# A change to a kernel

A Trainium2 kernel in raw Bass. Each change is traced through the code before it is run; then its result is given, and at the end why.

## The kernel

This version passes the check below. Parts that the changes do not touch are left out, as marked.

~~~python
from contextlib import ExitStack
import concourse.bass as bass
from concourse import mybir
F32 = mybir.dt.float32
F16 = mybir.dt.float16
BF16 = mybir.dt.bfloat16
I32 = mybir.dt.int32
U32 = mybir.dt.uint32
ALU = mybir.AluOpType
ACT = mybir.ActivationFunctionType
AX = mybir.AxisListType
P = 128
EPS = 1e-5
A_GUARD = 1e-8
WSCALE = 256.0
MAGIC = float(0x5F3759DF)
SQUARINGS = 6
def gru_moe_block(nc, x, wz, bz, wh, bh, ln_g, ln_b, abel_w, abel_b, gate_w, gate_b,
                  w1, b1, w2, b2, gens, mix_w, mix_b, out):
    B, T, D = x.shape
    E, _, DF = w1.shape
    NROT = gens.shape[0]
    assert D == P and T % P == 0 and DF % P == 0
    TOK = B * T
    NT = TOK // P
    CT = 4
    NCH = NT // CT
    CW = CT * P
# ... lines 29 to 48 stand in the diff
            return ctx.enter_context(nc.sbuf_tensor(name, shape, dt))
        def sem(name):
            return ctx.enter_context(nc.semaphore(name))
        bank = [ctx.enter_context(nc.psum_tensor(f"bank{i}", [P, 512], F32)) for i in range(8)]
        ident = sb("ident", [P, P])
# ... lines 54 to 57 left out
        ones_h = sb("ones_h", [2, P], F16)
        pair_no = sb("pair_no", [P, NP])
        pad_base = sb("pad_base", [P, NP])
        lo_tab = sb("lo_tab", [P, NP])
        hi_tab = sb("hi_tab", [P, NP])
# ... lines 63 to 69 stand in the diff
        bz_c = sb("bz_c", [P, 1])
        bh_c = sb("bh_c", [P, 1])
        g_c = sb("g_c", [P, 1])
        beta_c = sb("beta_c", [P, 2])
# ... lines 74 to 77 left out
        w1_n = sb("w1_n", [P, E, DF])
        b1_n = sb("b1_n", [E * FB, P])
        w2_n = sb("w2_n", [P, E * FB, P])
# ... lines 81 to 88 left out
        aw_hi = sb("aw_hi", [P, P], F16)
        aw_lo = sb("aw_lo", [P, P], F16)
        ab_hl = sb("ab_hl", [2, P], F16)
        ab_s = sb("ab_s", [2, P])
        ab_h = sb("ab_h", [2, P], F16)
        ab_l = sb("ab_l", [2, P])
        w1_hi = sb("w1_hi", [P, E, DF], F16)
# ... lines 96 to 103 stand in the diff
        b2_s = sb("b2_s", [2, E * P])
        b2_h = sb("b2_h", [2, E * P], F16)
        b2_l = sb("b2_l", [2, E * P])
        b2_hl = sb("b2_hl", [2, E * P], F16)
        mix_b_all = sb("mix_b_all", [P, 2 * P + 1])
# ... lines 109 to 121 left out
        rot = sb("rot", [P, P])
        st0 = sb("st0", [P, NT, 6])
        mv0 = sb("mv0", [P, NT, 2])
        nw0 = sb("nw0", [P, 4, NT])
        shift0 = sb("shift0", [P, NT])
# ... lines 127 to 140 left out
        rows = [sb(f"rows{i}", [P, CT, ROW]) for i in range(RB)]
# ... lines 142 to 153 left out
        pair = sb("pair", [P, CT])
        hot = sb("hot", [P, CT, NP], BF16)
        hsum = sb("hsum", [P, NP])
        carry = sb("carry", [P, NP], BF16)
# ... lines 158 to 185 stand in the diff
        w1_in = sem("w1_in")
        w2_in = sem("w2_in")
        x_in = [sem(f"x_in{i}") for i in range(NX)]
        spare_in = sem("spare_in")
# ... lines 190 to 196 left out
        w2t_copied = sem("w2t_copied")
        w2r_psum = sem("w2r_psum")
        w2r_copied = sem("w2r_copied")
        w2_hi_done = sem("w2_hi_done")
        w2_ready = sem("w2_ready")
# ... lines 202 to 238 left out
        scattered = [sem(f"scattered{i}") for i in range(RB)]
        pads_in = sem("pads_in")
        counts_psum = sem("counts_psum")
        pads_ready = sem("pads_ready")
# ... lines 243 to 245 left out
        row_in = [sem(f"row_in{i}") for i in range(RB)]
        x_psum = sem("x_psum")
        xhi_ready = sem("xhi_ready")
        xlo_ready = sem("xlo_ready")
        up_psum = [sem(f"up_psum{k}") for k in range(2)]
        h_ready = [sem(f"h_ready{k}") for k in range(2)]
        hhi_done = [sem(f"hhi_done{k}") for k in range(2)]
        hlo_ready = [sem(f"hlo_ready{k}") for k in range(2)]
        down_psum = [sem(f"down_psum{k}") for k in range(2)]
        abel_psum = sem("abel_psum")
        abel_ready = sem("abel_ready")
        ylo_done = sem("ylo_done")
        nonabel_ready = sem("nonabel_ready")
        dot_ready = sem("dot_ready")
        tg_ready = sem("tg_ready")
        diff_ready = sem("diff_ready")
        base_ready = sem("base_ready")
        part_done = sem("part_done")
        gate_done = sem("gate_done")
        fin_ready = sem("fin_ready")
        tok_ready = sem("tok_ready")
        stored = [sem(f"stored{i}") for i in range(2)]
        block = ctx.enter_context(nc.Block())
        def after(eng, s, n):
            if not isinstance(n, int) or n > 0:
                eng.wait_ge(s, n)
# ... lines 272 to 284 left out
        def load_experts(eng, table, group):
            table.clear()
            _, v = nc.values_load_multi_w_load_instructions(
                plan_e[:, bass.ds(group, 1), :].rearrange("p a n -> p (a n)"), engines=[eng], min_val=0, max_val=E - 1,
                skip_runtime_bounds_check_because="the plan's experts come from lo_tab and hi_tab")
# ... lines 290 to 294 left out
        def rsqrt(dve, tab, s, base_count, first_src_done):
            v, y, t, u = (tab[:, k, :] for k in range(4))
            n = [0]
            def link(ins):
                n[0] += 1
                ins.then_inc(s, 1)
                return n[0]
# ... lines 302 to 304 left out
            link(nc.vector.tensor_scalar(t.bitcast(I32), v.bitcast(I32), 1, None, ALU.logical_shift_right))
            wait()
            link(nc.vector.tensor_scalar(y.bitcast(I32), t.bitcast(I32), -1.0, MAGIC, ALU.mult, ALU.add))
            for _ in range(3):
                wait()
                link(nc.vector.tensor_tensor(t, y, y, ALU.mult))
                wait()
                link(nc.vector.scalar_tensor_tensor(u, t, -0.5, v, ALU.mult, ALU.mult))
                wait()
                link(nc.vector.scalar_tensor_tensor(y, u, 1.5, y, ALU.add, ALU.mult))
            assert n[0] == NEWTON
# ... lines 316 to 319 left out
        CONSTS = 19 + 2 * NP
# ... lines 321 to 325 left out
        def _(sp):
            for dst, src in ((wz_n[:], wz), (wh_n[:], wh), (bz_c[:], bz.rearrange("(p a) -> p a", a=1)),
                             (bh_c[:], bh.rearrange("(p a) -> p a", a=1))):
                sp.dma_start(dst, src).then_inc(attn_in, 16)
            sp.dma_start(a_1[:].rearrange("p (g d) -> p g d", g=NROT), gens.rearrange("g p d -> p g d")).then_inc(gens_in, 16)
            for c in range(NX):
                sp.dma_start(x_all[:, c * XT:(c + 1) * XT, :], x_tiles[:, c * XT:(c + 1) * XT, :]).then_inc(x_in[c], 16)
# ... lines 333 to 340 left out
                (mix_r[:, 2 * P:2 * P + 1], mix_b.rearrange("(a n) -> a n", a=1)),
            ):
                sp.dma_start(dst, src).then_inc(small_in, 16)
            sp.dma_start(w1_n[:], w1.rearrange("e d f -> d e f")).then_inc(w1_in, 16)
# ... lines 345 to 352 stand in the diff
            sp.wait_ge(pads_in, 16 * NP)
            def step(j, half, par, quarter, slot):
                if known(j, 0) is not None and j >= NS:
# ... lines 356 to 362 stand in the diff
            n = [0]
            def done(ins):
                n[0] += 1
                ins.then_inc(consts, 1)
            done(pool.memset(ident[:], 0.0))
# ... lines 368 to 370 left out
            done(pool.memset(ones_f[:], 1.0))
            done(pool.memset(ones_h[:], 1.0))
            done(pool.memset(row_sel[:], 0.0))
            done(pool.memset(zero_row[:], 0.0))
# ... lines 375 to 381 stand in the diff
                                    base=0, pattern=[[-1, P]], channel_multiplier=1))
            done(pool.affine_select(out=tri[:], in_=tri[:], compare_op=ALU.is_gt, fill=0.0,
                                    base=0, pattern=[[1, P]], channel_multiplier=-1))
            done(pool.affine_select(out=row_sel[:], in_=row_sel[:], compare_op=ALU.not_equal, fill=1.0,
# ... lines 386 to 392 stand in the diff
                done(pool.memset(lo_tab[:, k:k + 1], float(a)))
                done(pool.memset(hi_tab[:, k:k + 1], float(b)))
            assert n[0] == CONSTS
            def step(i, half, par, quarter, slot):
                ii = known(i, 0)
                if ii is None or ii < NCH:
                    pool.wait_ge(h_copied, i + 1)
                    after(pool, y2_ready, i)
                    pool.tensor_tensor(x1[:].rearrange("p t d -> p (t d)"), h_row[:],
                                       x_all[:, bass.ds(i * CT, CT), :].rearrange("p t d -> p (t d)"),
                                       ALU.add).then_inc(x1_ready, 1)
                if ii is None or ii >= 2:
                    wait_apart(pool, (pos_ready, i - 1))
                    s = (slot - 2) % RB
                    for t in range(CT):
                        pool.indirect_dma_start(
# ... lines 409 to 441 stand in the diff
            def done(ins):
                n[0] += 1
                ins.then_inc(prep_act, 1)
            act.wait_ge(attn_in, 64)
            done(act.activation(nbz[:], bz_c[:], ACT.Gelu))
            act.wait_ge(prep_act, 1)
            done(act.mul(nbz[:], bz_c[:], -0.5))
            act.wait_ge(prep_pe, 1)
            done(act.copy(wzh_t[:].rearrange("p a b -> p (a b)"), bank[0][:, 0:2 * P]))
            act.wait_ge(prep_pe, 2)
            done(act.copy(a_1t[:], bank[1][:, 0:RG]))
            act.wait_ge(prep_pe, 3)
            done(act.copy(a_2[:], bank[1][:, 0:RG]))
            done(act.copy(a_2t[:], bank[2][:, 0:RG]))
            act.wait_ge(prep_pe, 4)
            done(act.copy(a_3[:], bank[3][:, 0:RG]))
            done(act.mul(a_4t[:], bank[4][:, 0:RG], 1.0 / 24.0))
            act.wait_ge(prep_pe, 5)
            done(act.copy(em[0][:], bank[1][:, 0:RG]))
            act.wait_ge(prep_pe, 6)
            done(act.copy(emt[0][:], bank[2][:, 0:RG]))
            for k in range(SQUARINGS):
                act.wait_ge(prep_pe, 7 + k)
                done(act.copy(em[(k + 1) % 2][:], bank[1][:, 0:RG]))
                done(act.copy(emt[(k + 1) % 2][:], bank[2][:, 0:RG]))
            act.wait_ge(prep_pe, 7 + SQUARINGS)
            done(act.copy(f_s[:].rearrange("p a b -> p (a b)"), bank[1][:, 0:2 * P]))
            act.wait_ge(prep_pe, 8 + SQUARINGS)
            done(act.copy(rot[:], bank[2][:, 0:P]))
            assert n[0] == 12 + 2 * SQUARINGS
            act.wait_ge(prep_pe, PE_PREP)
            done(act.copy(gb_all[:], bank[7][:, 0:E]))
            assert n[0] == ACT_PREP
            act.wait_ge(stat0, STAT0)
            def normalize(i, par):
                after(act, xt_psum, i - 1)
                for t in range(CT):
                    c = i * CT + t
                    ins = act.activation(xn[par][:, t, :], x_all[:, bass.ds(c, 1), :].rearrange("p a d -> p (a d)"),
                                         ACT.Identity, bias=shift0[:, bass.ds(c, 1)], scale=nw0[:, 1, bass.ds(c, 1)])
                ins.then_inc(xn_ready, 1)
            def front(i):
                act.wait_ge(xt_psum, i + 1)
                after(act, v_psum, i)
                act.copy(x_t[:], bank[0][:]).then_inc(xt_ready, 1)
                act.wait_ge(u_psum, i + 1)
                after(act, ab_done, 2 * i)
                act.activation(tneg[:], bank[1][:], ACT.Tanh, bias=nbz[:], scale=-0.5).then_inc(tneg_ready, 1)
                act.wait_ge(v_psum, i + 1)
                act.activation(hcand[:], bank[2][:], ACT.Identity, bias=bh_c[:]).then_inc(hcand_ready, 1)
# ... lines 492 to 494 left out
            def step(i, half, par, quarter, slot):
                ii = known(i, 0)
                if ii is None or ii < NCH - 1:
                    front(i + 1)
                if ii is None or ii < NCH - 2:
                    normalize(i + 2, par)
                if ii is None or ii >= 2:
                    act.wait_ge(gap_ready, i - 1)
                    after(act, pos_ready, i - 2)
                    act.activation(th[:], gaps[:], ACT.Tanh).then_inc(th_ready, 1)
                if ii is None or 1 <= ii <= NCH:
                    act.wait_ge(y2t_psum, i)
                    after(act, lg_psum, i - 1)
                    act.copy(y2_t[:], bank[4][:]).then_inc(y2t_ready, 1)
                if ii is None or ii < NCH:
                    act.wait_ge(h_psum, i + 1)
                    after(act, x1_ready, i)
                    act.copy(h_row[:], bank[3][:]).then_inc(h_copied, 1)
            walk(act, step, NCH, RB)
            act.wait_ge(bt_psum, 1)
            act.copy(b1_t[:], bank[5][:, 0:E * FB])
            for k in range(2):
                ins = act.copy(b2_t[:, :, k], bank[5][:, 64:64 + E])
            ins.then_inc(bt_copied, 1)
            act.wait_ge(bias_psum, 1)
            act.mul(ab_s[:], bank[5][0:2, 0:P], WSCALE)
            for k in range(2):
                act.mul(b2_s[:, k * 512:(k + 1) * 512], bank[6 + k][0:2, :], WSCALE)
            act.copy(mix_b_all[:], bank[2][:, 0:2 * P + 1]).then_inc(bias_copied, 1)
            act.wait_ge(bias_copied, 1)
            act.mul(mixb_h[:], mix_b_all[:, 2 * P:2 * P + 1], 0.5).then_inc(bias_copied, 1)
            act.wait_ge(bias_copied, 2)
            for e in range(E):
# ... lines 528 to 538 stand in the diff
            experts = {}
            def tile(j, half, par, quarter, slot):
                jj = known(j, 0)
                if slot == 0 and (jj is None or jj < NS):
# ... lines 543 to 558 stand in the diff
                    act.wait_ge(dot_ready, j - 1)
# ... lines 560 to 577 stand in the diff
            n = [0]
            def done(ins):
                n[0] += 1
                ins.then_inc(prep_pe, 1)
            def mm(o, lhs, rhs, start=True, stop=True):
                return pe.matmul(o, lhs, rhs, start=start, stop=stop)
            def g(t, k):
                return t[:, k * P:(k + 1) * P]
            pe.wait_ge(consts, CONSTS)
            pe.wait_ge(attn_in, 64)
            pe.transpose(bank[0][:, 0:P], wz_n[:], ident[:])
            done(pe.transpose(bank[0][:, P:2 * P], wh_n[:], ident[:]))
            pe.wait_ge(prep_dve, 1)
            for k in range(NROT):
                ins = pe.transpose(g(bank[1], k), g(a_1, k), ident[:])
# ... lines 593 to 605 left out
            for k in range(NROT):
                mm(g(bank[1], k), g(a_4t, k), g(q_s, k), stop=False)
                ins = mm(g(bank[1], k), ident[:], g(p_s, k), start=False)
            done(ins)
            pe.wait_ge(prep_act, 9)
            for k in range(NROT):
                ins = pe.transpose(g(bank[2], k), g(em[0], k), ident[:])
# ... lines 613 to 625 left out
            mm(g(bank[1], 0), ident[:], g(e, 0), start=False, stop=False)
            mm(g(bank[1], 0), ident[:], g(e, 1), start=False)
            mm(g(bank[1], 1), g(e, 1), g(et, 0), stop=False)
            mm(g(bank[1], 1), ident[:], g(et, 0), start=False, stop=False)
            done(mm(g(bank[1], 1), ident[:], g(et, 1), start=False))
# ... lines 631 to 653 left out
            def step(i, half, par, quarter, slot):
# ... lines 655 to 672 left out
                if b:
                    pe.wait_ge(y2_ready, i)
                    after(pe, y2t_ready, i - 1)
                    for t in range(CT):
                        ins = pe.transpose(g(bank[4], t), rows[(slot - 1) % RB][:, t, 0:P], ident[:])
                    ins.then_inc(y2t_psum, 1)
                if a:
                    pe.wait_ge(scan_done, i + 1)
                    after(pe, h_copied, i)
                    for t in range(CT):
                        ins = pe.transpose(g(bank[3], t), g(hseq[par], t), ident[:])
                    ins.then_inc(h_psum, 1)
                if b:
                    pe.wait_ge(y2t_ready, i)
                    after(pe, lg_copied, i - 1)
# ... lines 688 to 690 left out
            walk(pe, step, NCH, RB)
            pe.wait_ge(carry_ready, NCH)
            pe.wait_ge(rank_done, NCH)
            mm(bank[7][:, 0:NP], ones_b[:], carry[:]).then_inc(counts_psum, 1)
            pe.transpose(bank[5][:, 0:E * FB], b1_n[:], ident[0:E * FB, 0:E * FB])
            pe.transpose(bank[5][:, 64:64 + E], b2_n[:], ident[0:E, 0:E]).then_inc(bt_psum, 1)
            pe.wait_ge(plan_step, PLAN)
            for q in range(3):
                ins = pe.transpose(bank[6][0:1, q * P:(q + 1) * P], plan_f[:, q:q + 1], ident[:])
# ... lines 700 to 703 left out
            for ex in range(E):
                mm(bank[6 + ex // 4][0:2, (ex % 4) * P:(ex % 4 + 1) * P], b2_t[:, ex, :], rot[:])
            for ex in range(E):
                for f in range(FB):
                    mm(bank[1][:, ex * FB + f:ex * FB + f + 1], w1_n[:, ex, f * P:(f + 1) * P], beta_c[:, 0:1])
# ... lines 709 to 712 left out
            def w2_turn(ex):
                if ex >= 2:
                    pe.wait_ge(w2t_copied, ex - 1)
                for f in range(FB):
                    ins = pe.transpose(g(bank[(3, 0)[ex % 2]], f), w2_n[:, ex * FB + f, :], ident[:])
# ... lines 718 to 720 left out
            for ex in range(E):
                if ex + 1 < E:
                    w2_turn(ex + 1)
                pe.wait_ge(w2t_copied, ex + 1)
# ... lines 725 to 731 stand in the diff
            pe.wait_ge(bias_step, BIAS)
            experts = {}
            def tile(j, half, par, quarter, slot):
                jj = known(j, 0)
                if slot == 0:
                    load_experts(mybir.EngineType.PE, experts, quarter)
# ... lines 738 to 768 stand in the diff
                if jj == 0:
                    turn(0, 0, 1)
# ... lines 771 to 781 stand in the diff
                    turn(j + 1, (slot + 1) % RB, quarter + (slot + 1) // RB + 1)
                if here:
                    up(1)
                if prev:
                    down(1)
            walk(pe, tile, NS, RB)
        @block.vector
        def _(dve):
            n = [0]
            def done(ins):
                n[0] += 1
                ins.then_inc(prep_dve, 1)
            def rows_split(dst, hi, lo, src, k):
                nc.vector.tensor_copy(hi, src).then_inc(bias_step, 1)
                dve.wait_ge(bias_step, k + 1)
                nc.vector.scalar_tensor_tensor(lo, src, 1.0, hi, ALU.mult, ALU.subtract).then_inc(bias_step, 1)
                dve.wait_ge(bias_step, k + 2)
                nc.vector.tensor_scalar(lo, lo, row_sel[:, 1:2], None, ALU.mult).then_inc(bias_step, 1)
                dve.wait_ge(bias_step, k + 3)
                nc.vector.scalar_tensor_tensor(dst, hi, row_sel[:, 0:1], lo, ALU.mult, ALU.add).then_inc(bias_step, 1)
            dve.wait_ge(gens_in, 16)
            done(nc.vector.tensor_scalar(a_1[:], a_1[:], 2.0 ** -SQUARINGS, None, ALU.mult))
            def stats(c):
                dve.wait_ge(x_in[c], 16)
                for t in range(c * XT, (c + 1) * XT):
                    ins = nc.vector.bn_stats(st0[:, t, :], x_all[:, t, :])
# ... lines 808 to 817 left out
            id3 = ident[:].rearrange("p (a d) -> p a d", a=1).broadcast_to([P, NROT, P])
# ... lines 819 to 837 left out
            def scan_inputs(i):
# ... lines 839 to 843 left out
                nc.vector.scalar_tensor_tensor(bneg[:], omz[:], 1.0, hcand[:], ALU.subtract, ALU.mult).then_inc(ab_done, 1)
            scan_inputs(0)
            def step(i, half, par, quarter, slot):
# ... lines 847 to 853 left out
                if c:
# ... lines 855 to 866 left out
                    nc.vector.tensor_tensor(gap[:], mx[:, :, 0], mx[:, :, 1], ALU.subtract).then_inc(route, 1)
# ... lines 868 to 918 left out
                def one_hot():
                    dve.wait_ge(route, r1 + 10)
                    nc.vector.tensor_tensor(
                        hot[:], pair_no[:].rearrange("p (a n) -> p a n", a=1).broadcast_to([P, CT, NP]),
                        pair[:].rearrange("p (t a) -> p t a", a=1).broadcast_to([P, CT, NP]), ALU.is_equal).then_inc(hot_ready, 1)
# ... lines 924 to 937 left out
                if b:
                    newton_step(2)
                    after(dve, scattered[(slot - 1) % RB], 16 * CT * (quarter if slot else quarter - 1))
                    nc.vector.tensor_copy(rb[:, :, MEAN_R], mv1[:, :, 0])
                    nc.vector.tensor_copy(rb[:, :, TOKEN], tok_no[:, bass.ds((i - 1) * CT, CT)])
                    newton_end(2)
                if b:
                    dve.wait_ge(newton, n1 + NEWTON1)
                    for k in range(CT):
                        ins = nc.vector.tensor_scalar(rb[:, k, 0:P], x1[:, k, :], mv1[:, k, 0:1],
                                                      nw1[:, 1, CT + k:CT + k + 1], ALU.subtract, ALU.mult)
                    ins.then_inc(y2_ready, 1)
                    nc.vector.tensor_tensor(sy[:], nw1[:, 0, CT:2 * CT], nw1[:, 1, CT:2 * CT], ALU.mult).then_inc(sy_done, 1)
                if a:
                    dve.wait_ge(ab_done, 2 * (i + 1))
                    after(dve, h_psum, i - 1)
                    for k in range(BPC):
                        at = slice(k * T, (k + 1) * T)
                        ins = nc.vector.tensor_tensor_scan(hseq[par][:, at], acoef[:, at], bneg[:, at], 0.0,
                                                           ALU.mult, ALU.subtract)
                    ins.then_inc(scan_done, 1)
                if b:
                    dve.wait_ge(sy_done, i)
                    nc.vector.scalar_tensor_tensor(rb[:, :, SCALE_R], nw1[:, 1, 0:CT], 1.0, sy[:], ALU.add, ALU.mult)
                if c:
                    dve.wait_ge(rank_psum, i - 1)
                    nc.vector.tensor_tensor(rsel[:].rearrange("p t n -> p (t n)"), hot[:].rearrange("p t n -> p (t n)"),
                                            bank[7][:, 0:CT * NP], ALU.mult).then_inc(rank_done, 1)
# ... lines 966 to 968 left out
                    nc.vector.tensor_scalar(rc[:, :, W_LO], th[:], 0.5 / WSCALE, 0.5 / WSCALE, ALU.mult, ALU.add)
                    nc.vector.tensor_scalar(rc[:, :, W_HI], th[:], -0.5 / WSCALE, 0.5 / WSCALE, ALU.mult, ALU.add)
# ... lines 971 to 973 left out
                    nc.vector.scalar_tensor_tensor(pos[(slot - 2) % RB][:], pair[:], float(REGION), rank[:],
                                                   ALU.mult, ALU.add).then_inc(pos_ready, 1)
                if ii is None or ii < NCH - 1:
                    scan_inputs(i + 1)
            walk(dve, step, NCH, RB)
            k = [0]
            def link(ins):
                k[0] += 1
                ins.then_inc(plan_step, 1)
# ... lines 983 to 993 stand in the diff
            link(nc.vector.tensor_scalar(at_or_after, first, part_no[:, 0:1], None, ALU.is_le))
            nc.vector.tensor_reduce(p_no, at_or_after, AX.X, ALU.add)
            link(nc.vector.tensor_tensor(tmp, at_or_after, first, ALU.mult))
            link(nc.vector.tensor_reduce(p_first, tmp, AX.X, ALU.max))
            link(nc.vector.tensor_scalar(p_no, p_no, -1.0, None, ALU.add))
            link(nc.vector.tensor_scalar(at_or_after, pair_no[:], p_no, None, ALU.is_equal))
            nc.vector.tensor_tensor(tiles, at_or_after, lo_tab[:], ALU.mult)
            nc.vector.tensor_tensor(used, part_no[:], upto[:, NP - 1:NP], ALU.is_lt)
            nc.vector.tensor_tensor(within, part_no[:], p_first, ALU.subtract)
# ... lines 1003 to 1009 stand in the diff
            assert k[0] == PLAN
            dve.wait_ge(plan_psum, 1)
            W = RB + 1
            nc.vector.tensor_copy(plan_e[:, 0, :], bank[6][0:1, 0:2 * W + 2])
            nc.vector.tensor_copy(plan_row[:], bank[6][0:1, 2 * P:3 * P]).then_inc(plan_step, 1)
            dve.wait_ge(plan_step, PLAN + 1)
            for q in range(2):
                src = bank[6][0:1, q * P:q * P + NS]
                nc.vector.tensor_copy(plan_e[:, 1:NG + 1, q * W], src.rearrange("p (g k) -> p g k", k=RB)[:, :, RB - 1])
                ins = nc.vector.tensor_copy(plan_e[:, :, q * W + 1:(q + 1) * W],
                                            bank[6][0:1, q * P:q * P + NS + RB].rearrange("p (g k) -> p g k", k=RB))
# ... lines 1021 to 1023 left out
            nc.vector.tensor_scalar(g256[:], g_c[:], WSCALE, None, ALU.mult).then_inc(w1_hi_done, 1)
            dve.wait_ge(w1_hi_done, 1)
            nc.vector.tensor_scalar(aw_hi[:], aw_n[:], g256[:, 0:1], None, ALU.mult)
            nc.vector.tensor_scalar(w1_hi[:], w1_n[:], g256[:, 0:1], None, ALU.mult).then_inc(w1_hi_done, 1)
            dve.wait_ge(w1_hi_done, 2)
            nc.vector.scalar_tensor_tensor(aw_lo[:], aw_n[:], g256[:, 0:1], aw_hi[:], ALU.mult, ALU.subtract)
            nc.vector.scalar_tensor_tensor(w1_lo[:], w1_n[:], g256[:, 0:1], w1_hi[:], ALU.mult, ALU.subtract).then_inc(w1_ready, 1)
            dve.wait_ge(bias_psum, 1)
            dve.wait_ge(bias_copied, 1)
            nc.vector.tensor_tensor(b1_s[:], bank[1][:, 0:E * FB], b1_t[:], ALU.add).then_inc(bias_step, 1)
            rows_split(ab_hl[:], ab_h[:], ab_l[:], ab_s[:], 1)
            rows_split(b2_hl[:], b2_h[:], b2_l[:], b2_s[:], 5)
# ... lines 1036 to 1088 stand in the diff
         "L0_ffn_w2", "L0_ffn_b2", "L0_ffn_gens", "L0_ffn_mix_w", "L0_ffn_mix_b"]
def kernel(**inputs):
    import numpy as np
    import concourse.bacc as bacc
# ... lines 1093 to 1095 left out
    for name in NAMES:
        a = np.ascontiguousarray(inputs[name])
        arrays[f"in_{name}"] = a
        args.append(nc.dram_tensor(f"in_{name}", a.shape, mybir.dt.from_np(a.dtype), kind="ExternalInput").ap())
    shape = inputs["L0_attn_x"].shape
    args.append(nc.dram_tensor("result", shape, F32, kind="ExternalOutput").ap())
# ... lines 1102 to 1104 left out
~~~

## The check

Each version is built for the chip and then run in the instruction-level simulator with its race detector on. The run must end, and the outputs must be finite and agree with the reference within bounds. A version can fail by a data race, a semaphore race, a deadlock, NaN or inf, wrong values, a read of memory that it has not written, or a refusal by the build. The simulator fills memory that was never written with NaN and refuses most reads of bytes that still belong to an earlier tile. The race detector takes semaphore waits and drains, with what follows from them, as order. Queue order serves between TensorE's matmuls and transposes, except in the row-tile case below; on another engine it does not order a compute instruction's write after an earlier compute instruction's read, whatever the distance. It also counts as data races, when nothing orders them, two engines on one PSUM bank and 32-partition quadrant, reads included; two matmuls from different row tiles of one tiling mode into one bank and quadrant; and two Pool instructions in which different Q7 cores both read or both write the same 16 partitions, the cores being counted from each operand's start partition. A wait on an engine's compute instruction covers its earlier compute instructions. Most reads of SBUF or PSUM bytes last written under another tensor's name are refused, padding included.

## Change 1, to the kernel above

~~~diff
--- before.py
+++ after.py
@@ -29,20 +29,22 @@
     BPC = CW // T
     FB = DF // P
     NP = E * (E - 1) // 2
-    REGION = TOK + P
+    HT = 2
+    TS = HT * P
+    REGION = TOK + TS
     SPARE = NP * REGION
-    NS = NT + NP
+    NS = TOK // TS + NP
     ROW = P + 5
     W_LO, W_HI, SCALE_R, MEAN_R, TOKEN = P, P + 1, P + 2, P + 3, P + 4
     NX = 4
     RB = 4
     NG = NS // RB
     XT = NT // NX
-    assert NS <= P and NCH % RB == 0 and NS % RB == 0
+    assert NS + RB <= P and TOK % TS == 0 and NCH % RB == 0 and NS % RB == 0
     PAIRS = [(a, b) for a in range(E) for b in range(a + 1, E)]
     x_tiles = x.rearrange("b t d -> (b t) d").rearrange("(n p) d -> p n d", p=P)
     out_rows = out.rearrange("b t d -> (b t) d")
-    slots = nc.dram_tensor("slots", [SPARE + P, ROW], F32).ap()
+    slots = nc.dram_tensor("slots", [SPARE + TS, ROW], F32).ap()
     ctx = ExitStack()
     with ctx:
         def sb(name, shape, dt=F32):
@@ -63,7 +65,7 @@
         part_no = sb("part_no", [P, 1])
         tok_no = sb("tok_no", [P, NT])
         row_sel = sb("row_sel", [2, 2])
-        zero_row = sb("zero_row", [P, ROW])
+        zero_row = sb("zero_row", [P, HT, ROW])
         x_all = sb("x_all", [P, NT, P])
         wz_n = sb("wz_n", [P, P])
         wh_n = sb("wh_n", [P, P])
@@ -96,8 +98,6 @@
         w1_lo = sb("w1_lo", [P, E, DF], F16)
         b1_t = sb("b1_t", [P, E * FB])
         b1_s = sb("b1_s", [P, E * FB])
-        w2_t = [sb(f"w2_t{i}", [P, DF]) for i in range(2)]
-        w2_f = [sb(f"w2_f{i}", [P, FB, P]) for i in range(2)]
         w2_hi = sb("w2_hi", [P, E * FB, P], F16)
         w2_lo = sb("w2_lo", [P, E * FB, P], F16)
         b2_t = sb("b2_t", [P, E, 2])
@@ -158,28 +158,36 @@
         rsel = sb("rsel", [P, CT, NP])
         rank = sb("rank", [P, CT])
         pos = [sb(f"pos{i}", [P, CT], I32) for i in range(RB)]
-        pad_at = sb("pad_at", [P, NP], I32)
+        pad_at = sb("pad_at", [1, NP], I32)
         cnt_i = sb("cnt_i", [P, 2, NP], I32)
         pl = sb("pl", [P, 6, NP])
         pc = sb("pc", [P, 8])
         plan_f = sb("plan_f", [P, 3])
         plan_e = sb("plan_e", [1, NG + 1, 2 * (RB + 1) + 2], I32)
         plan_row = sb("plan_row", [1, P], I32)
-        srow = [sb(f"srow{i}", [P, ROW]) for i in range(RB)]
-        x_hi = [sb(f"x_hi{i}", [P, P], F16) for i in range(2)]
-        x_lo = [sb(f"x_lo{i}", [P, P], F16) for i in range(2)]
-        h_f = [sb(f"h_f{k}", [P, DF]) for k in range(2)]
-        h_hi = [[sb(f"h_hi{k}{i}", [P, DF], F16) for i in range(2)] for k in range(2)]
-        h_lo = [[sb(f"h_lo{k}{i}", [P, DF], F16) for i in range(2)] for k in range(2)]
-        cat = [x_all[:, 2 * i:2 * i + 2, :].rearrange("p a d -> p (a d)") for i in range(2)]
-        prod = x_all[:, 4:6, :].rearrange("p a d -> p (a d)")
-        y_lo, diff, part = (x_all[:, i, :] for i in range(6, 9))
-        base = [x_all[:, i, :] for i in range(9, 11)]
-        fin = [x_all[:, i, :] for i in range(11, 13)]
-        dot = [sb(f"dot{i}", [P, 1]) for i in range(2)]
-        tg = sb("tg", [P, 1])
-        gate = sb("gate", [P, 1])
-        tok_i = [sb(f"tok_i{i}", [P, 1], I32) for i in range(2)]
+        srow = [sb(f"srow{i}", [P, HT, ROW]) for i in range(RB)]
+        x_hi = [sb(f"x_hi{i}", [P, TS], F16) for i in range(2)]
+        x_lo = [sb(f"x_lo{i}", [P, TS], F16) for i in range(2)]
+        h_hi = [[sb(f"h_hi{k}{i}", [P, FB, TS], F16) for i in range(2)] for k in range(2)]
+        h_lo = [[sb(f"h_lo{k}{i}", [P, FB, TS], F16) for i in range(2)] for k in range(2)]
+        dot = [sb(f"dot{i}", [P, HT]) for i in range(2)]
+        tg = sb("tg", [P, HT])
+        gate = sb("gate", [P, HT])
+        tok_i = [sb(f"tok_i{i}", [P, HT], I32) for i in range(2)]
+        placed = [0]
+        def in_x(blocks):
+            k = placed[0]
+            placed[0] += blocks
+            assert placed[0] <= NT
+            return x_all[:, k:k + blocks, :]
+        h_f = [in_x(FB * HT).rearrange("p (f s) d -> p f (s d)", f=FB) for k in range(2)]
+        cat = [in_x(2 * HT).rearrange("p (s a) d -> p s (a d)", s=HT) for i in range(2)]
+        prod = in_x(2 * HT).rearrange("p (s a) d -> p s (a d)", s=HT)
+        y_lo, diff, part = in_x(HT), in_x(HT), in_x(HT)
+        base = [in_x(HT) for i in range(2)]
+        fin = [in_x(HT) for i in range(2)]
+        w2_t = [in_x(FB) for i in range(2)]
+        w2_f = [in_x(FB) for i in range(2)]
         attn_in = sem("attn_in")
         small_in = sem("small_in")
         gens_in = sem("gens_in")
@@ -345,8 +353,14 @@
             sp.dma_start(w2_n[:].rearrange("p (e f) d -> p e f d", e=E),
                          w2.rearrange("e (f p) d -> p e f d", p=P)).then_inc(w2_in, 16)
             sp.wait_ge(consts, CONSTS)
-            sp.dma_start(slots[SPARE:SPARE + P, :], zero_row[:]).then_inc(spare_in, 16)
+            sp.dma_start(slots[SPARE:SPARE + TS, :].rearrange("(s p) r -> p s r", p=P), zero_row[:]).then_inc(spare_in, 16)
             sp.wait_ge(spare_in, 16)
+            sp.wait_ge(pads_ready, 1)
+            _, pads = nc.values_load_multi_w_load_instructions(
+                pad_at[:], engines=[mybir.EngineType.SP], min_val=0, max_val=SPARE - TS,
+                skip_runtime_bounds_check_because="a bucket holds at most TOK of its TOK + TS rows")
+            for at in pads:
+                sp.dma_start(slots[bass.ds(at, TS), :].rearrange("(s p) r -> p s r", p=P), zero_row[:]).then_inc(pads_in, 16)
             sp.wait_ge(plan_ready, 1)
             for s in scattered:
                 sp.wait_ge(s, 16 * CT * NCH // RB)
@@ -356,7 +370,7 @@
                     return
                 at = sp.value_load(plan_row[:, bass.ds(j, 1)], min_val=0, max_val=SPARE)
                 after(sp, tok_ready, j - RB + 1)
-                sp.dma_start(srow[slot][:], slots[bass.ds(at, P), :]).then_inc(row_in[slot], 16)
+                sp.dma_start(srow[slot][:], slots[bass.ds(at, TS), :].rearrange("(s p) r -> p s r", p=P)).then_inc(row_in[slot], 16)
             walk(sp, step, NS, RB)
         @block.gpsimd
         def _(pool):
@@ -375,7 +389,7 @@
             done(pool.memset(pl[:, 5, :], 1.0))
             done(pool.memset(carry[:], 0.0))
             pool.wait_ge(consts, n[0])
-            done(pool.memset(zero_row[:, TOKEN:TOKEN + 1], float(TOK)))
+            done(pool.memset(zero_row[:, :, TOKEN:TOKEN + 1], float(TOK)))
             done(pool.affine_select(out=ident[:], in_=ident[:], compare_op=ALU.not_equal, fill=1.0,
                                     base=0, pattern=[[-1, P]], channel_multiplier=1))
             done(pool.affine_select(out=ident2[:], in_=ident2[:], compare_op=ALU.not_equal, fill=2.0,
@@ -386,7 +400,7 @@
                                     base=0, pattern=[[-1, 2]], channel_multiplier=1))
             exact = dict(allow_small_or_imprecise_dtypes=True)
             done(pool.iota(pair_no[:], pattern=[[1, NP]], base=0, channel_multiplier=0, **exact))
-            done(pool.iota(pad_base[:], pattern=[[REGION, NP]], base=0, channel_multiplier=1, **exact))
+            done(pool.iota(pad_base[:], pattern=[[REGION, NP]], base=0, channel_multiplier=0, **exact))
             done(pool.iota(part_no[:], pattern=[[0, 1]], base=0, channel_multiplier=1, **exact))
             done(pool.iota(tok_no[:], pattern=[[P, NT]], base=0, channel_multiplier=1, **exact))
             for k, (a, b) in enumerate(PAIRS):
@@ -409,33 +423,29 @@
                             out=slots, out_offset=bass.IndirectOffsetOnAxis(ap=pos[s][:, t:t + 1], axis=0),
                             in_=rows[s][:, t, :], in_offset=None).then_inc(scattered[s], 16)
             walk(pool, step, NCH, RB)
-            pool.wait_ge(pads_ready, 1)
-            for k in range(NP):
-                pool.indirect_dma_start(
-                    out=slots, out_offset=bass.IndirectOffsetOnAxis(ap=pad_at[:, k:k + 1], axis=0),
-                    in_=zero_row[:], in_offset=None).then_inc(pads_in, 16)
             def tile(j, half, par, quarter, slot):
                 jj = known(j, 0)
                 if jj is None or jj >= 2:
-                    after(pool, stored[par], 16 * (half - 1))
+                    after(pool, stored[par], 16 * HT * (half - 1))
                     pool.wait_ge(part_done, j - 1)
                     pool.wait_ge(base_ready, j - 1)
-                    pool.tensor_tensor(fin[par][:], part, base[par][:], ALU.add).then_inc(fin_ready, 1)
+                    pool.tensor_tensor(fin[par], part, base[par], ALU.add).then_inc(fin_ready, 1)
                     wait_apart(pool, (fin_ready, j - 1))
-                    pool.tensor_copy(tok_i[par][:], srow[(slot - 2) % RB][:, TOKEN:TOKEN + 1]).then_inc(tok_ready, 1)
+                    pool.tensor_copy(tok_i[par][:], srow[(slot - 2) % RB][:, :, TOKEN]).then_inc(tok_ready, 1)
                     wait_apart(pool, (tok_ready, j - 1))
-                    pool.indirect_dma_start(
-                        out=out_rows, out_offset=bass.IndirectOffsetOnAxis(ap=tok_i[par][:, 0:1], axis=0),
-                        in_=fin[par][:], in_offset=None, bounds_check=TOK - 1, oob_is_err=False,
-                    ).then_inc(stored[par], 16)
+                    for h in range(HT):
+                        pool.indirect_dma_start(
+                            out=out_rows, out_offset=bass.IndirectOffsetOnAxis(ap=tok_i[par][:, h:h + 1], axis=0),
+                            in_=fin[par][:, h, :], in_offset=None, bounds_check=TOK - 1, oob_is_err=False,
+                        ).then_inc(stored[par], 16)
                 if jj is None or 1 <= jj <= NS:
                     pool.wait_ge(dot_ready, j)
                     after(pool, part_done, j - 1)
-                    pool.tensor_tensor(diff, cat[1 - par][:, P:2 * P], cat[1 - par][:, 0:P],
+                    pool.tensor_tensor(diff, cat[1 - par][:, :, P:2 * P], cat[1 - par][:, :, 0:P],
                                        ALU.subtract).then_inc(diff_ready, 1)
             walk(pool, tile, NS, RB)
             for s in stored:
-                pool.wait_ge(s, 16 * NS // 2)
+                pool.wait_ge(s, 16 * HT * NS // 2)
         @block.scalar
         def _(act):
             n = [0]
@@ -528,11 +538,11 @@
                 act.wait_ge(w2t_psum, e + 1)
                 if e >= 2:
                     act.wait_ge(w2r_psum, e - 1)
-                act.copy(w2_t[e % 2][:], bank[(3, 0)[e % 2]][:]).then_inc(w2t_copied, 1)
+                act.copy(w2_t[e % 2].rearrange("p f d -> p (f d)"), bank[(3, 0)[e % 2]][:]).then_inc(w2t_copied, 1)
                 act.wait_ge(w2r_psum, e + 1)
                 if e >= 2:
                     act.wait_ge(w2_ready, e - 1)
-                act.mul(w2_f[e % 2][:].rearrange("p a b -> p (a b)"), bank[(4, 1)[e % 2]][:],
+                act.mul(w2_f[e % 2].rearrange("p a b -> p (a b)"), bank[(4, 1)[e % 2]][:],
                         WSCALE).then_inc(w2r_copied, 1)
             act.wait_ge(bias_step, BIAS)
             act.wait_ge(plan_ready, 1)
@@ -543,16 +553,17 @@
                     load_experts(mybir.EngineType.Activation, experts, quarter)
                 def up(k):
                     e = experts[slot][k]
-                    act.wait_ge(up_psum[k], j + 1)
                     after(act, hlo_ready[k], j)
-                    h = h_f[k]
                     for f in range(FB):
-                        ins = act.activation(h[:, f * P:(f + 1) * P], bank[1 + k][:, f * P:(f + 1) * P],
+                        if f % 2 == 0:
+                            act.wait_ge(up_psum[k], 2 * j + f // 2 + 1)
+                        ins = act.activation(h_f[k][:, f, :], bank[1 + 2 * k + f // 2][:, f % 2 * TS:(f % 2 + 1) * TS],
                                              ACT.Gelu, bias=b1_s[:, bass.ds(e * FB + f, 1)], scale=1.0 / WSCALE)
-                    ins.then_inc(h_ready[k], 1)
+                        if f % 2:
+                            ins.then_inc(h_ready[k], 1)
                 if jj == 0:
                     act.wait_ge(x_psum, 1)
-                    act.copy(x_hi[0][:], bank[0][:, 0:P]).then_inc(xhi_ready, 1)
+                    act.copy(x_hi[0][:], bank[0][:, 0:TS]).then_inc(xhi_ready, 1)
                 if jj is None or jj < NS:
                     up(0)
                 if jj is None or jj >= 2:
@@ -560,18 +571,23 @@
                     act.activation(tg[:], dot[par][:], ACT.Tanh, bias=mixb_h[:], scale=0.5).then_inc(tg_ready, 1)
                 if jj is None or jj < NS - 1:
                     act.wait_ge(x_psum, j + 2)
-                    after(act, up_psum[1], j)
-                    act.copy(x_hi[1 - par][:], bank[0][:, 0:P]).then_inc(xhi_ready, 1)
+                    after(act, up_psum[1], 2 * j)
+                    act.copy(x_hi[1 - par][:], bank[0][:, 0:TS]).then_inc(xhi_ready, 1)
                 if jj is None or jj < NS:
                     up(1)
                     act.wait_ge(abel_psum, j + 1)
                     after(act, part_done, j - 1)
-                    act.activation(cat[par][:, 0:P], bank[5][:, 0:P], ACT.Gelu, scale=1.0 / WSCALE)\
-                       .then_inc(abel_ready, 1)
+                    act.activation(cat[par][:, :, 0:P], bank[7][:, 0:TS].rearrange("p (s d) -> p s d", s=HT), ACT.Gelu,
+                                   scale=1.0 / WSCALE).then_inc(abel_ready, 1)
+                    act.wait_ge(h_ready[1], 2 * (j + 1))
+                    after(act, down_psum[1], j - 1)
+                    act.copy(h_hi[1][par][:], h_f[1]).then_inc(hhi_done[1], 1)
                     after(act, fin_ready, j - 1)
-                    act.activation(base[par][:], srow[slot][:, 0:P], ACT.Identity,
-                                   bias=srow[slot][:, MEAN_R:MEAN_R + 1],
-                                   scale=srow[slot][:, SCALE_R:SCALE_R + 1]).then_inc(base_ready, 1)
+                    for h in range(HT):
+                        ins = act.activation(base[par][:, h, :], srow[slot][:, h, 0:P], ACT.Identity,
+                                             bias=srow[slot][:, h, MEAN_R:MEAN_R + 1],
+                                             scale=srow[slot][:, h, SCALE_R:SCALE_R + 1])
+                    ins.then_inc(base_ready, 1)
             walk(act, tile, NS, RB)
         @block.tensor
         def _(pe):
@@ -725,7 +741,7 @@
                 if ex >= 2:
                     pe.wait_ge(w2r_copied, ex - 1)
                 for f in range(FB):
-                    ins = mm(g(bank[(4, 1)[ex % 2]], f), g(w2_t[ex % 2], f), rot[:])
+                    ins = mm(g(bank[(4, 1)[ex % 2]], f), w2_t[ex % 2][:, f, :], rot[:])
                 ins.then_inc(w2r_psum, 1)
             pe.wait_ge(w2_ready, E)
             pe.wait_ge(w1_ready, 1)
@@ -738,31 +754,37 @@
                 def turn(j, slot, n):
                     pe.wait_ge(row_in[slot], 16 * n)
                     after(pe, xlo_ready, j)
-                    pe.transpose(bank[0][:, 0:P], srow[slot][:, 0:P], ident[:]).then_inc(x_psum, 1)
+                    for h in range(HT):
+                        ins = pe.transpose(bank[0][:, h * P:(h + 1) * P], srow[slot][:, h, 0:P], ident[:])
+                    ins.then_inc(x_psum, 1)
                 def up(k):
                     e = experts[slot][k]
                     pe.wait_ge(xlo_ready, j + 1)
-                    after(pe, h_ready[k], j)
                     for f in range(FB):
-                        o = g(bank[1 + k], f)
+                        if f % 2 == 0:
+                            after(pe, h_ready[k], 2 * j - 1 + f // 2)
+                        o = bank[1 + 2 * k + f // 2][:, f % 2 * TS:(f % 2 + 1) * TS]
                         hi = w1_hi[:, bass.ds(e, 1), f * P:(f + 1) * P].rearrange("p a n -> p (a n)")
                         lo = w1_lo[:, bass.ds(e, 1), f * P:(f + 1) * P].rearrange("p a n -> p (a n)")
                         mm(o, hi, x_hi[par][:], stop=False)
                         mm(o, hi, x_lo[par][:], start=False, stop=False)
                         ins = mm(o, lo, x_hi[par][:], start=False)
-                    ins.then_inc(up_psum[k], 1)
+                        if f % 2:
+                            ins.then_inc(up_psum[k], 1)
                 def down(k):
                     e = experts[slot - 1][k]
                     pe.wait_ge(hlo_ready[k], j)
                     after(pe, ylo_done if k == 0 else nonabel_ready, j - 1)
-                    o = bank[3 + k][:, 0:P]
                     for f in range(FB):
                         at = bass.ds(e * FB + f, 1)
                         hi, lo = (w[:, at, :].rearrange("p a n -> p (a n)") for w in (w2_hi, w2_lo))
-                        mm(o, g(h_hi[k][1 - par], f), hi, start=(f == 0), stop=False)
-                        mm(o, g(h_hi[k][1 - par], f), lo, start=False, stop=False)
-                        mm(o, g(h_lo[k][1 - par], f), hi, start=False, stop=False)
-                    ins = mm(o, ones_h[:], b2_hl[:, bass.ds(e * P, P)], start=False)
+                        for h in range(HT):
+                            o, part_h = g(bank[5 + k], h), slice(h * P, (h + 1) * P)
+                            mm(o, h_hi[k][1 - par][:, f, part_h], hi, start=(f == 0 and h == 0), stop=False)
+                            mm(o, h_hi[k][1 - par][:, f, part_h], lo, start=False, stop=False)
+                            mm(o, h_lo[k][1 - par][:, f, part_h], hi, start=False, stop=False)
+                    for h in range(HT):
+                        ins = mm(g(bank[5 + k], h), ones_h[:], b2_hl[:, bass.ds(e * P, P)], start=False, stop=(h == HT - 1))
                     ins.then_inc(down_psum[k], 1)
                 here = jj is None or jj < NS
                 prev = jj is None or 1 <= jj <= NS
@@ -771,11 +793,13 @@
                 if here:
                     up(0)
                     after(pe, abel_ready, j)
-                    o = bank[5][:, 0:P]
-                    mm(o, ones_h[:], ab_hl[:], stop=False)
-                    mm(o, x_hi[par][:], aw_hi[:], start=False, stop=False)
-                    mm(o, x_hi[par][:], aw_lo[:], start=False, stop=False)
-                    mm(o, x_lo[par][:], aw_hi[:], start=False).then_inc(abel_psum, 1)
+                    for h in range(HT):
+                        o, part_h = g(bank[7], h), slice(h * P, (h + 1) * P)
+                        mm(o, x_hi[par][:, part_h], aw_hi[:], stop=False)
+                        mm(o, x_hi[par][:, part_h], aw_lo[:], start=False, stop=False)
+                        mm(o, x_lo[par][:, part_h], aw_hi[:], start=False, stop=False)
+                        ins = mm(o, ones_h[:], ab_hl[:], start=False)
+                    ins.then_inc(abel_psum, 1)
                 if prev:
                     down(0)
                 if jj is None or jj < NS - 1:
@@ -983,11 +1007,11 @@
                 dve.wait_ge(plan_step, k[0])
             counts = bank[7][:, 0:NP]
             dve.wait_ge(counts_psum, 1)
-            nc.vector.tensor_tensor(pad_at[:], pad_base[:], counts, ALU.add).then_inc(pads_ready, 1)
+            nc.vector.tensor_tensor(pad_at[:], pad_base[0:1, :], bank[7][0:1, 0:NP], ALU.add).then_inc(pads_ready, 1)
             tiles, upto, first, at_or_after, tmp, ones_np = (pl[:, q, :] for q in range(6))
             p_no, p_first, used, within = pc[:, 0:1], pc[:, 1:2], pc[:, 2:3], pc[:, 3:4]
-            link(nc.vector.tensor_scalar(cnt_i[:, 0, :], counts, float(P - 1), None, ALU.add))
-            link(nc.vector.tensor_scalar(cnt_i[:, 1, :], cnt_i[:, 0, :], P.bit_length() - 1, None, ALU.logical_shift_right))
+            link(nc.vector.tensor_scalar(cnt_i[:, 0, :], counts, float(TS - 1), None, ALU.add))
+            link(nc.vector.tensor_scalar(cnt_i[:, 1, :], cnt_i[:, 0, :], TS.bit_length() - 1, None, ALU.logical_shift_right))
             link(nc.vector.tensor_scalar(tiles, cnt_i[:, 1, :], 1.0, None, ALU.max))
             link(nc.vector.tensor_tensor_scan(upto, ones_np, tiles, 0.0, ALU.mult, ALU.add))
             link(nc.vector.tensor_tensor(first, upto, tiles, ALU.subtract))
@@ -1003,7 +1027,7 @@
             link(nc.vector.tensor_tensor(tmp, at_or_after, hi_tab[:], ALU.mult))
             nc.vector.tensor_reduce(plan_f[:, 0:1], tiles, AX.X, ALU.add)
             nc.vector.tensor_reduce(plan_f[:, 1:2], tmp, AX.X, ALU.add)
-            link(nc.vector.tensor_scalar(within, within, float(P), float(-SPARE), ALU.mult, ALU.add))
+            link(nc.vector.tensor_scalar(within, within, float(TS), float(-SPARE), ALU.mult, ALU.add))
             link(nc.vector.scalar_tensor_tensor(within, p_no, float(REGION), within, ALU.mult, ALU.add))
             link(nc.vector.tensor_tensor(within, within, used, ALU.mult))
             link(nc.vector.tensor_scalar(plan_f[:, 2:3], within, float(SPARE), None, ALU.add))
@@ -1036,53 +1060,63 @@
             for ex in range(E):
                 at = slice(ex * FB, (ex + 1) * FB)
                 dve.wait_ge(w2r_copied, ex + 1)
-                nc.vector.tensor_copy(w2_hi[:, at, :], w2_f[ex % 2][:]).then_inc(w2_hi_done, 1)
+                nc.vector.tensor_copy(w2_hi[:, at, :], w2_f[ex % 2]).then_inc(w2_hi_done, 1)
                 dve.wait_ge(w2_hi_done, ex + 1)
-                nc.vector.tensor_tensor(w2_lo[:, at, :], w2_f[ex % 2][:], w2_hi[:, at, :], ALU.subtract).then_inc(w2_ready, 1)
+                nc.vector.tensor_tensor(w2_lo[:, at, :], w2_f[ex % 2], w2_hi[:, at, :], ALU.subtract).then_inc(w2_ready, 1)
             def tile(j, half, par, quarter, slot):
                 jj = known(j, 0)
                 here = jj is None or jj < NS
                 prev = jj is None or 1 <= jj <= NS
-                def split(j, par, k):
-                    dve.wait_ge(h_ready[k], j + 1)
-                    after(dve, down_psum[k], j - 1)
-                    nc.vector.tensor_copy(h_hi[k][par][:], h_f[k][:]).then_inc(hhi_done[k], 1)
+                def split(k):
+                    if k == 0:
+                        dve.wait_ge(h_ready[0], 2 * (j + 1))
+                        after(dve, down_psum[0], j - 1)
+                        nc.vector.tensor_copy(h_hi[0][par][:], h_f[0]).then_inc(hhi_done[0], 1)
                     dve.wait_ge(hhi_done[k], j + 1)
-                    nc.vector.tensor_tensor(h_lo[k][par][:], h_f[k][:], h_hi[k][par][:], ALU.subtract)\
+                    nc.vector.tensor_tensor(h_lo[k][par][:], h_f[k], h_hi[k][par][:], ALU.subtract)\
                       .then_inc(hlo_ready[k], 1)
                 def low_x(j, par):
                     dve.wait_ge(xhi_ready, j + 1)
-                    nc.vector.tensor_tensor(x_lo[par][:], bank[0][:, 0:P], x_hi[par][:], ALU.subtract).then_inc(xlo_ready, 1)
+                    nc.vector.tensor_tensor(x_lo[par][:], bank[0][:, 0:TS], x_hi[par][:], ALU.subtract).then_inc(xlo_ready, 1)
                 if jj == 0:
                     low_x(0, 0)
                 row, both = srow[(slot - 1) % RB], cat[1 - par]
                 if prev:
                     dve.wait_ge(down_psum[0], j)
-                    nc.vector.tensor_scalar(y_lo, bank[3][:, 0:P], row[:, W_LO:W_LO + 1], None, ALU.mult).then_inc(ylo_done, 1)
+                    for h in range(HT):
+                        ins = nc.vector.tensor_scalar(y_lo[:, h, :], bank[5][:, h * P:(h + 1) * P],
+                                                      row[:, h, W_LO:W_LO + 1], None, ALU.mult)
+                    ins.then_inc(ylo_done, 1)
                 if jj is None or jj >= 2:
                     dve.wait_ge(tg_ready, j - 1)
                     nc.vector.tensor_scalar(gate[:], tg[:], 0.5, 0.5, ALU.mult, ALU.add).then_inc(gate_done, 1)
                 if jj is None or jj < NS - 1:
-                    after(dve, up_psum[1], j)
+                    after(dve, up_psum[1], 2 * j)
                     low_x(j + 1, 1 - par)
                 if jj is None or jj >= 2:
                     dve.wait_ge(gate_done, j - 1)
                     dve.wait_ge(diff_ready, j - 1)
                     after(dve, fin_ready, j - 2)
-                    nc.vector.scalar_tensor_tensor(part, diff, gate[:, 0:1], cat[par][:, 0:P],
-                                                   ALU.mult, ALU.add).then_inc(part_done, 1)
+                    for h in range(HT):
+                        ins = nc.vector.scalar_tensor_tensor(part[:, h, :], diff[:, h, :], gate[:, h:h + 1],
+                                                             cat[par][:, h, 0:P], ALU.mult, ALU.add)
+                    ins.then_inc(part_done, 1)
                 if here:
-                    split(j, par, 0)
+                    split(0)
                 if prev:
                     dve.wait_ge(down_psum[1], j)
-                    nc.vector.scalar_tensor_tensor(both[:, P:2 * P], bank[4][:, 0:P], row[:, W_HI:W_HI + 1], y_lo,
-                                                   ALU.mult, ALU.add).then_inc(nonabel_ready, 1)
+                    for h in range(HT):
+                        ins = nc.vector.scalar_tensor_tensor(both[:, h, P:2 * P], bank[6][:, h * P:(h + 1) * P],
+                                                             row[:, h, W_HI:W_HI + 1], y_lo[:, h, :], ALU.mult, ALU.add)
+                    ins.then_inc(nonabel_ready, 1)
                     dve.wait_ge(nonabel_ready, j)
                     dve.wait_ge(abel_ready, j)
-                    nc.vector.tensor_tensor_reduce(prod, both[:], mix_b_all[:, 0:2 * P], 1.0, 0.0,
-                                                   ALU.mult, ALU.add, dot[1 - par][:]).then_inc(dot_ready, 1)
+                    for h in range(HT):
+                        ins = nc.vector.tensor_tensor_reduce(prod[:, h, :], both[:, h, :], mix_b_all[:, 0:2 * P], 1.0, 0.0,
+                                                             ALU.mult, ALU.add, dot[1 - par][:, h:h + 1])
+                    ins.then_inc(dot_ready, 1)
                 if here:
-                    split(j, par, 1)
+                    split(1)
             walk(dve, tile, NS, RB)
 NAMES = ["L0_attn_x", "L0_attn_Wz", "L0_attn_bz", "L0_attn_Wh", "L0_attn_bh", "L0_ffn_ln_g", "L0_ffn_ln_b",
          "L0_ffn_abel_w", "L0_ffn_abel_b", "L0_ffn_gate_w_moe", "L0_ffn_gate_b_moe", "L0_ffn_w1", "L0_ffn_b1",
~~~

### Trace

1. Hunks in order.
 - Sizes: HT=2, TS=256, REGION=TOK+256, NS=TOK/256+NP, new asserts, `slots` gets TS spare rows.
 - `zero_row` becomes [P,2,ROW]; `w2_t`, `w2_f` leave their own tensors.
 - `pad_at` becomes [1,NP]; `srow`, `x_hi/x_lo`, `h_hi/h_lo` double; `in_x` cuts `x_all` into blocks for h_f, cat, prod, y_lo, diff, part, base, fin, w2_t, w2_f.
 - SP: spare write of 256 rows, then NP direct pad writes from registers; row loads of 256 rows.
 - Pool: pad_base without channel term; indirect pads removed; two stores per tile.
 - ACT: w2 copies into `x_all`; up in two increments; abel from bank 7; new `hhi_done[1]` copy; base per half.
 - PE: up banks 1,2 / 3,4; down 5,6; abel 7.
 - DVE: counts in units of 256, per-half ops, `split(1)` without its own hi copy.

2. Sizes. `b2_s[:, k * 512...]` for k<2 over E*P gives E=8, so NP=28. `act.copy(w2_t..., bank[..][:])` gives DF=512, FB=4. Blocks: h_f 16, cat 8 (24), prod 4 (28), y_lo/diff/part 6 (34), base 4 (38), fin 4 (42), w2_t 8 (50), w2_f 8 (58). `assert placed[0] <= NT` needs NT>=58. NCH%4 with CT=4 makes NT a multiple of 16, and the old `NS <= P` gave NT+28<=128, so 64, 80 or 96 satisfy it. The shape of x is not printed. With NT=64, NS=60, 60%4=0 and 64<=128.

3. Space. Freed: w2_t 4096, w2_f 4096, h_f 4096 = 12288 B per partition. Added: zero_row 532, srow 2128, x_hi/x_lo 1024, h_hi/h_lo 8*1024 = 8192, about 11.9 KB; small tensors add tens of bytes. The total does not grow.

4. Are `x_all` bytes reused while the first loop still reads them? Pool reads them in the x1 add, ACT in `normalize`. ACT writes w2_t after `bt_psum`; PE issues that after `rank_done, NCH`, which DVE reaches after the last x1 and routing. ACT's own reads end in xn_ready, which feeds the PE chain to the same point. The tensor name remains `x_all`, so no foreign-name read arises. w2_t and w2_f occupy blocks 42-57, apart from the tile buffers. Their reuse keeps `w2r_psum, e - 1` and `w2_ready, e - 1`.

5. Pads. Bucket k has ranks 0..c-1 in region k; the pad covers k*REGION+c to +255. At c=TOK it ends exactly at the region end, as REGION=TOK+TS. The maximum start, 27*REGION+TOK = SPARE-TS, equals `max_val`. A tile set ends at most 255 rows past c, or at row 255 for c=0, so every row loaded is written. `pad_at[0]` is row 0 of pad_base plus row 0 of counts, both fp32, written as I32; SP waits `pads_ready, 1`. Pool's zero_row writes are covered by CONSTS.

6. Do the pads race with scatters in flight? SP writes pads before waiting for `scattered`. Rows c.. and ranks <c are disjoint bytes, and pads of different k are in different regions. Loads follow both `scattered` and `pads_in, 16 * NP`; the only wait on pads_in is for the full total. Closed on bytes. The register load asks for 28 values on SP; what the allocator permits is not printed, a residual risk.

7. Plan. Units: (c+255)>>8 since 256.bit_length()-1=8; `within*256 - SPARE + p_no*REGION` stays below 2^24. Sum of max(1,ceil(c/256)) is at most TOK/256+28 = NS. Unused positions give SPARE, whose 256 rows are written.

8. Up, k=0. Tile 0: waits at -1 and 0 are skipped. PE fills bank 1 with f=0,1, inc 1; bank 2 with f=2,3, inc 2. ACT waits `2*j + f//2 + 1` = 1, 2. Tile 5: PE waits h_ready 9 before bank 1 and 10 before bank 2; ACT's tile 4 gives exactly 9 and 10. No bank is shared in time. The second group's start clears bits only, and the first group is complete, so its data stays.

9. Down. One start on bank 5+k at f=0,h=0. Is h=1's first product, with start=False, added onto stale data? The Trainium skill's PSUM page says first_mm clears bits of the whole 2 KiB bank in the written quadrants, and a later flagless matmul overwrites where the bit is clear. Columns 128:256 have clear bits and are overwritten at f=0,h=1, then accumulate. h=0's bits are not cleared again. Both halves get bias at the end. This closes as correct. Abel uses complete sequential groups in bank 7, with `abel_ready, j` before reuse.

10. Banks on entry. ACT read banks 5, 6, 7, 2 before `bias_copied`; DVE waits for it before the BIAS chain, and PE waits `bias_step, BIAS`. Banks 1 and 4 close by `w2_ready, E`; banks 3 and 0 by w2t_copied E. All free.

11. x. `up_psum[1], 2*j` means both halves of tile j-1 are finished, and abel j-1 was issued earlier on PE; x_hi/x_lo[1-par] are free. Bank 0 is rewritten only after `xlo_ready`, which follows ACT's read through xhi_ready.

12. The moved hi copy. ACT waits `h_ready[1], 2*(j+1)` (its own write) and `down_psum[1], j-1`, the last reader of that parity. DVE then waits `hhi_done[1], j+1` and writes h_lo. h_f[1] is rewritten after `hlo_ready[1], j`, after both readers. Did the lost DVE self-wait order something else? y_lo write before nonabel read: at j=1 `split(0)` waits DVE's own `hhi_done[0]`; at j>=2 `gate_done` also covers it; at j=NS gate_done does. prod rewrites: the same waits lie between trips. part read to gate rewrite: covered by hhi_done[0]. Closed.

13. Does it create a cycle? Step j: PE up(0), abel, down(0) on hlo_ready[0] from step j-1, turn, up(1), down(1). ACT up(0), tg on dot j-1, x copy, up(1), abel on part_done j-1, hi copy on down_psum[1] j-1, base. DVE y_lo, gate, low_x, part, split(0), nonabel, dot, split(1). DVE part needs tg, diff j-1 and ACT's x copy, all before ACT's abel. The hi copy needs PE step j-1. Base needs fin j-1, whose part comes earlier in DVE's step. At j=0, 1 absent pieces carry no waits; at NS, NS+1 only old tiles remain. No cycle.

14. Row buffers and stores. SP reuses srow after `tok_ready, j-RB+1`; Pool issued that after part_done and base_ready for the tile, covering the DVE, ACT and PE reads. Stores: two per tile, waits 32*(half-1); final 16*2*60/2 = 960 = 30 tiles*32 per parity. Row s*128+p lands in srow[p,s], and token, weight, scale and mean are indexed by the same half.

15. Operand legality. up streams 256 columns into half a bank; down and abel 128. Pool touches SBUF only, at partition 0 throughout; its row-strided token read is along the free dimension. Two DVE SBUF inputs start in partition 0. PSUM is never written by ACT or DVE here.

16. No fault was found. The riskiest new access is down's start-less h=1 group in the shared bank, closed by `start=(f == 0 and h == 0)` being issued first. Remaining doubts are SP's 28 live values and the unprinted NT. The forecast is a pass.

Verdict before the run: it passes the check (chance of passing: 77 in 100).

### Result

The version passed the check.

## Why change 1 passed

A near version failed with a data race:

~~~text
RaceCondition: Single-core race (core 0)
WRITE(x_all) without proper synchronization with prior op WRITE(x_all) which is DVE instruction #1181, but this WRITE is only synchronized with DVE instructions through #1180.
Prior Instruction I-8456 : DVE TENSOR_TENSOR_REDUCE wait:S[abel_ready]>=1 out=[dt.float32@x_all_set+3072:[[8192, 128], [1, 256]], dt.float32@dot0_set:[[2, 128], [1, 1]]] in=[dt.float32@x_all_set+2048:[[8192, 128], [1, 256]], dt.float32@mix_b_all_set:[[257, 128], [1, 256]], 0, 1] isa_opcode=174 verify=True op_name=TENSOR_TENSOR_REDUCE rd1_en=True subdim=0 shape=CustomDveShape.TTSS imm2=0.0 row=1 perf_max=0 stateful=False 
[cut]
~~~

From that version to this one:

~~~diff
--- before.py
+++ after.py
@@ -183,5 +183,5 @@
         h_f = [in_x(FB * HT).rearrange("p (f s) d -> p f (s d)", f=FB) for k in range(2)]
         cat = [in_x(2 * HT).rearrange("p (s a) d -> p s (a d)", s=HT) for i in range(2)]
-        prod = in_x(2).rearrange("p a d -> p (a d)")
+        prod = in_x(2 * HT).rearrange("p (s a) d -> p s (a d)", s=HT)
         y_lo, diff, part = in_x(HT), in_x(HT), in_x(HT)
         base = [in_x(HT) for i in range(2)]
@@ -1113,5 +1113,5 @@
                     dve.wait_ge(abel_ready, j)
                     for h in range(HT):
-                        ins = nc.vector.tensor_tensor_reduce(prod, both[:, h, :], mix_b_all[:, 0:2 * P], 1.0, 0.0,
+                        ins = nc.vector.tensor_tensor_reduce(prod[:, h, :], both[:, h, :], mix_b_all[:, 0:2 * P], 1.0, 0.0,
                                                              ALU.mult, ALU.add, dot[1 - par][:, h:h + 1])
                     ins.then_inc(dot_ready, 1)
~~~

The easiest place to break is the scratch output of the mixing dot product. One `tensor_tensor_reduce` per tile has become two, back to back on DVE in `for h in range(HT):`, with no wait between them. `prod = in_x(2 * HT)` and the output `prod[:, h, :]` give each half its own 256 floats, and `dot[1 - par][:, h:h + 1]` gives each its own column. Between tiles, `dve.wait_ge(nonabel_ready, j)` waits on a later DVE instruction and so covers the previous pair.

In the near version both halves wrote one `prod` of two blocks. The message shows it: DVE instruction #1181, a TENSOR_TENSOR_REDUCE writing `x_all_set+3072`, is followed by another write to `x_all` that is synchronized only through #1180. Offset 3072 is block 24, where `prod` begins after 16 blocks of `h_f` and 8 of `cat`. The later operation is cut from the message; it is likely the h=1 reduction.

The deciding rule comes from the message and the check: two DVE writes to the same bytes need a wait or an explicit drain between them, and queue position gives no order. No printed line reads `prod`, so what the near version would do to results on a chip is not run.

The trace in hindsight. The forecast was right, but no step tested the deciding place. Step 12 checks `prod` only "between trips", not its two writes inside one trip; step 16 names the `down` group in the shared bank as riskiest.

Step 12 is false in "part read to gate rewrite: covered by hhi_done[0]" for the last trip. At j=NS `split(0)` is skipped, and `dve.wait_ge(nonabel_ready, j)` orders that read before the rewrite at NS+1.

The message's row of 8192 floats gives NT=64, so the 58 placed blocks fit and NS=60; that settles step 2's doubt. The pass settles the build doubt about 28 register values in step 6. Step 4 rests partly on left-out lines of the first loop.

To carry over. When one DVE instruction becomes a loop over halves, check every output operand, including a scratch output that nothing reads, for bytes that two successive trips both write without a wait.
